# A change to a kernel

A Trainium2 kernel in raw Bass. Each change is traced through the code before it is run; then its result is given, and at the end why.

## The inputs

The reference program's inputs, by name, type and shape:

~~~text
x: float32 [1, 2048, 256]
ctx_1024: float32 [1, 1601, 256]
mask_BxSxS2_ik1: int32 [1, 2048, 1601]
L0_attn_wq: float32 [256, 256]
L0_attn_w_down: float32 [256, 128]
L0_attn_wk_up: float32 [128, 256]
L0_attn_wv_up: float32 [128, 256]
L0_attn_wo: float32 [256, 256]
L0_xattn_Wq: float32 [1024, 256]
L0_xattn_bq: float32 [1024]
L0_xattn_Wk: float32 [1024, 256]
L0_xattn_bk: float32 [1024]
L0_xattn_Wv: float32 [1024, 256]
L0_xattn_bv: float32 [1024]
L0_xattn_Wo: float32 [256, 1024]
L0_xattn_bo: float32 [256]
L0_ffn_weight: float32 [256, 256]
L0_ffn_ln_gamma: float32 [256]
L0_ffn_ln_beta: float32 [256]
~~~

## The kernel

This version passes the check below. Parts that the changes do not touch are left out, as marked.

~~~python
from contextlib import ExitStack
import concourse.bass as bass
from concourse import mybir
F32 = mybir.dt.float32
BF16 = mybir.dt.bfloat16
I32 = mybir.dt.int32
U32 = mybir.dt.uint32
ALU = mybir.AluOpType
ACT = mybir.ActivationFunctionType
AX_X = mybir.AxisListType.X
ReduceOp = bass.bass_isa.ReduceOp
P = 128
T, E = 2048, 256
EC = E // P
H, D = 16, 16
HALF = D // 2
TILES = T // P
BLK = 512
NB = T // BLK
TPB = BLK // P
PAGE = 64
G = 4
NG = H // G
VW = D + 1
LN_EPS = 1e-5
ATTN_SCALE = float(D) ** -0.5
NEG_BIG = -1e30
Q_PIECES = [0, 0, 0, 1, 1, 2]
K_PIECES = [0, 1, 2, 0, 1, 0]
TERM_ROWS = D * len(Q_PIECES)
SHIFT_ROWS = 2
STACK = TERM_ROWS + SHIFT_ROWS
# ... lines 33 to 40 left out
def banks(psum, first, n=1):
    return psum[:, first * BLK:(first + n) * BLK]
def project(nc, ctx, io, keep, psum):
    def sb(name, shape, dt=F32):
        return ctx.enter_context(nc.sbuf_tensor(name, shape, dt))
    def sem(name):
        return ctx.enter_context(nc.semaphore(name))
    x, ident, v_all = keep["x"], keep["ident"], keep["v_all"]
# ... lines 49 to 52 left out
    cos = sb("cos", [P, NB, BLK])
    sin = sb("sin", [P, NB, BLK])
# ... lines 55 to 61 left out
    xn_t = sb("xn_t", [P, EC, BLK])
    lat_t = sb("lat_t", [P, BLK])
    prod_a = sb("prod_a", [P, 4, BLK])
    prod_b = sb("prod_b", [P, 4, BLK])
    rot = sb("rot", [P, 4, BLK])
    rest = sb("rest", [P, 4, BLK])
    piece = [sb(f"piece{n}", [P, 4, BLK], BF16) for n in range(3)]
    x_bank = [banks(psum, 0), banks(psum, 1)]
    lat_bank = banks(psum, 2)
    v_bank = [banks(psum, 2), banks(psum, 3)]
    qk_bank = [[banks(psum, 4), banks(psum, 5)], [banks(psum, 6), banks(psum, 7)]]
# ... lines 73 to 76 left out
    const_ready = sem("const_ready")
# ... lines 78 to 95 left out
    with nc.Block() as block:
        @block.sync
        def _(sp):
# ... lines 99 to 103 left out
            with sp.Fori(0, NB) as tb:
                for n in range(3):
                    for u in range(4):
                        sp.wait_ge(piece_done[n], tb * 4 + u + 1)
                        dst = io["pieces"][u // 2, tb, n, u % 2].rearrange("f h t -> h f t")
                        sp.dma_start(dst, piece[n][:, u, :]).then_inc(piece_sent[n], 16)
            for n in range(3):
                sp.wait_ge(piece_sent[n], 16 * 4 * NB)
        @block.gpsimd
        def _(pool):
            nc.gpsimd.memset(ident[:, :], 0.0).then_inc(ident_ready, 1)
            nc.gpsimd.memset(minus_half[:, :], -0.5).then_inc(const_ready, 1)
            nc.gpsimd.memset(v_all[:, :, :, D:VW], 1.0).then_inc(const_ready, 1)
            nc.gpsimd.memset(keep["mask_row"][:, :], 0.0).then_inc(const_ready, 1)
            nc.gpsimd.memset(keep["ones"][:, :], 1.0).then_inc(const_ready, 1)
            pool.wait_ge(ident_ready, 1)
            nc.gpsimd.affine_select(out=ident[:, :], in_=ident[:, :], compare_op=ALU.not_equal, fill=1.0,
                                    base=0, pattern=[[-1, P]], channel_multiplier=1).then_inc(ident_ready, 1)
# ... lines 122 to 127 stand in the diff
                pool.wait_ge(var_done, tb + 1)
                nc.gpsimd.tensor_tensor(rstd[:, :], var[:, :], minus_half[:, :], ALU.pow).then_inc(rstd_done, 1)
            def rotate(tb):
                for u in range(4):
                    pool.wait_ge(prod_done, tb * 8 + 2 * u + 2)
                    pool.wait_ge(piece_done[0], tb * 4)
                    pool.wait_ge(rest_done, tb * 4)
                    op = ALU.add if u % 2 else ALU.subtract
                    nc.gpsimd.tensor_tensor(rot[:, u, :], prod_a[:, u, :], prod_b[:, u, :], op).then_inc(rot_done, 1)
                pool.wait_ge(piece_sent[2], tb * 64)
# ... lines 138 to 142 left out
            pool.wait_ge(const_ready, 6)
            norm(0)
            with pool.Fori(0, NB - 1) as tb:
# ... lines 146 to 149 left out
        def _(dve):
            def norm(tb):
# ... lines 152 to 155 left out
                dve.sem_inc(waits_met, 1)
# ... lines 157 to 160 left out
                for k in range(TPB):
                    nc.vector.tensor_scalar(xn[:, k, :], x[:, tb * TPB + k, :], mv[:, k, 0:1], rstd[:, k:k + 1],
                                            ALU.subtract, ALU.mult).then_inc(xn_ready, 1)
            def rotate(tb):
                dve.wait_ge(rot_done, tb * 4)
                for s in range(2):
                    dve.wait_ge(qk_ready, tb * 2 + s + 1)
                    even, odd = qk_bank[s]
                    for u, a, b in ((2 * s, cos, sin), (2 * s + 1, sin, cos)):
                        nc.vector.tensor_tensor(prod_a[:, u, :], even, a[:, tb, :], ALU.mult).then_inc(prod_done, 1)
                        nc.vector.tensor_tensor(prod_b[:, u, :], odd, b[:, tb, :], ALU.mult).then_inc(prod_done, 1)
# ... lines 172 to 179 left out
            with dve.Fori(0, NB - 1) as tb:
# ... lines 181 to 184 left out
        def _(act):
            for name, tile in (("cos", cos), ("sin", sin)):
                table = io[name].rearrange("f (b t) -> f (b t)", t=BLK)
                src = bass.AP(table.tensor, 0, [[0, H], [T, HALF], [1, T]])
                act.dma_start(tile[:, :, :].rearrange("p b t -> p (b t)"), src).then_inc(rope_loaded, 16)
            def project_copies(tb):
# ... lines 191 to 197 left out
                for k in range(2):
                    act.wait_ge(v_ready, tb * 2 + k + 1)
                    for n in range(2):
                        src = v_bank[k][:, n * E:(n + 1) * E].rearrange("p (h d) -> p h d", h=H)
                        nc.scalar.activation(v_all[:, tb * TPB + 2 * k + n, :, 0:D], src,
                                             ACT.Copy).then_inc(v_copied, 1)
            def cut(tb):
                for n, src, made in ((0, rot, rot_done), (1, rest, rest_done)):
                    act.wait_ge(piece_sent[n], tb * 64)
                    if n:
                        act.wait_ge(piece_done[2], tb * 4)
                    for u in range(4):
                        act.wait_ge(made, tb * 4 + u + 1)
                        nc.scalar.activation(piece[n][:, u, :], src[:, u, :], ACT.Copy).then_inc(piece_done[n], 1)
            act.wait_ge(const_ready, 3)
            project_copies(0)
            with act.Fori(0, NB - 1) as tb:
                project_copies(tb + 1)
                cut(tb)
            cut(NB - 1)
        @block.tensor
        def _(pe):
            pe.wait_ge(ident_ready, 2)
            pe.wait_ge(w_loaded, 64)
            with pe.Fori(0, NB) as tb:
                pe.wait_ge(xn_ready, tb * TPB + TPB)
                pe.wait_ge(xt_copied, tb * EC)
                for c in range(EC):
                    for k in range(TPB):
                        last = nc.tensor.transpose(x_bank[c][:, k * P:(k + 1) * P], xn[:, k, c * P:(c + 1) * P],
                                                   ident[:, :])
# ... lines 229 to 236 left out
                    last = nc.tensor.matmul(v_bank[k // 2][:, (k % 2) * E:(k % 2 + 1) * E],
                                            lat_t[:, k * P:(k + 1) * P], w_v[:, :], start=True, stop=True)
                    if k % 2:
                        last.then_inc(v_ready, 1)
                pe.wait_ge(prod_done, tb * 8)
                for n in range(2):
                    for c in range(EC):
                        last = nc.tensor.matmul(qk_bank[0][n], w_q[:, c, n::2], xn_t[:, c, :],
                                                start=c == 0, stop=c == EC - 1)
                last.then_inc(qk_ready, 1)
# ... lines 247 to 254 stand in the diff
        keys = P * (r + 1)
        per = BLK // keys
        per = per if G % per == 0 else 1
        units += [[(h + n, r, b, keys, n * keys) for n in range(per)] for h in range(0, G, per)]
    return units
def attend(nc, ctx, io, keep, psum):
    def sb(name, shape, dt=F32):
        return ctx.enter_context(nc.sbuf_tensor(name, shape, dt))
    def sem(name):
        return ctx.enter_context(nc.semaphore(name))
    ident, v_all, attn = keep["ident"], keep["v_all"], keep["attn"]
    mask_row, ones = keep["mask_row"], keep["ones"]
    q_stack = sb("q_stack", [P, NB, H, BLK], BF16)
# ... lines 268 to 286 stand in the diff
    neg_max_done = sem("neg_max_done")
    shift_done = sem("shift_done")
# ... lines 289 to 304 stand in the diff
        stream += [("unit", k, n) for n in range(len(units[b]))]
        if k:
            stream.insert(len(stream) - len(units[b]) + TURN_LAG, ("turn", k - 1, 0))
    stream.append(("turn", len(order) - 1, 0))
    def cut(k):
        if k + 2 >= len(order):
# ... lines 311 to 333 stand in the diff
        for g in range(LOOPED, NG):
            body(b, g)
    with nc.Block() as block:
        @block.sync
        def _(sp):
            def load(b):
                d = [io["pieces"][s, b] for s in range(2)]
                row = H * BLK
                for n, rows in ((0, 3), (1, 2), (2, 1)):
                    at = sum(D * Q_PIECES.count(m) for m in range(n))
                    src = bass.AP(d[0].tensor, d[0].offset + n * D * row, [[0, rows], [row, D], [1, row]])
                    dst = q_stack[at:at + D * rows, b, :, :].rearrange("p h t -> p (h t)")
                    sp.dma_start(dst, src).then_inc(stack_loaded[b], 16)
                for at, rows in ((0, 3), (3, 2), (5, 1)):
                    src = bass.AP(d[1].tensor, d[1].offset, [[row, D * rows], [1, row]])
                    dst = k_stack[D * at:D * (at + rows), b, :, :].rearrange("p h t -> p (h t)")
                    sp.dma_start(dst, src).then_inc(stack_loaded[b], 16)
            def send_shift(b, g):
                sp.wait_ge(shift_done, index(b, g) * 2 + 2)
                for n in range(SHIFT_ROWS):
                    dst = q_stack[TERM_ROWS + n:TERM_ROWS + n + 1, b, bass.ds(g * G, G), :]
                    sp.dma_start(dst, shift[:, n, :]).then_inc(shift_sent, 16)
            load(0)
            for b in range(NB):
                if b + 1 < NB:
                    load(b + 1)
                with sp.Fori(0, NG) as g:
                    send_shift(b, g)
            sp.wait_ge(shift_sent, 16 * SHIFT_ROWS * NG * NB)
        @block.gpsimd
        def _(pool):
            one_bits = 0x3F803F80
# ... lines 366 to 397 stand in the diff
                            dve.wait_ge(neg_max_done, index(b, g))
                        unit = units[b][n]
                        h, r, c, keys, _ = unit[0]
                        m = len(unit)
                        src = bank[:, 0:m * keys].rearrange("p (m k) -> p m k", m=m)
                        nc.vector.tensor_reduce(part_max[:, h:h + m, r, c:c + 1], src, axis=AX_X,
                                                op=ALU.max).then_inc(m_read, 1)
                        if n == len(units[b]) - 1:
# ... lines 406 to 412 stand in the diff
                        dve.wait_ge(shift_done, index(b, g) * 2 + 1)
                        nc.vector.tensor_tensor(shift[:, 1, :], rows, shift[:, 0, :],
# ... lines 415 to 464 stand in the diff
                            last = nc.tensor.matmul(out, q_stack[0:TERM_ROWS, b, g * G + h, r * P:(r + 1) * P],
# ... lines 466 to 531 stand in the diff
    def sem(name):
        return ctx.enter_context(nc.semaphore(name))
    x, attn, ident = keep["x"], keep["attn"], keep["ident"]
    ctx_t, w_qk, bias_c, v_out = keep["ctx_t"], keep["w_qk"], keep["bias_c"], keep["v_out"]
    x2_t, row_fill, w_tern = keep["x2_t"], keep["row_fill"], keep["w_tern"]
    wo = sb("wo", [P, EC, E])
    cw_q = sb("cw_q", [P, HC, E + 1])
    cw_k = sb("cw_k", [P, HC, E])
    cw_v = sb("cw_v", [P, HC, E])
    cw_o = sb("cw_o", [P, HC, E])
    b_k = sb("b_k", [P, HC])
# ... lines 543 to 553 left out
    attn_t = sb("attn_t", [P, EC, BLK])
# ... lines 555 to 563 left out
    a_bank = [banks(psum, 0), banks(psum, 1)]
    y_bank = [banks(psum, 2), banks(psum, 3)]
    n_bank = [banks(psum, 4), banks(psum, 5)]
    w_bank = [banks(psum, 6), banks(psum, 7)]
# ... lines 568 to 595 left out
    V_FIRST = 7
    V_PAIRS = -(-S2_TILES // 2)
    N_W = V_FIRST + V_PAIRS
    with nc.Block() as block:
        @block.sync
        def _(sp):
# ... lines 602 to 610 left out
            sp.dma_start(b_o[:, :], bass.AP(io["bo"].tensor, 0, [[0, P], [1, E]])).then_inc(cross_w_loaded, 16)
# ... lines 612 to 614 left out
        def _(pool):
# ... lines 616 to 618 left out
            def stage(tb):
                pool.wait_ge(a_ready, tb * EC)
                nc.gpsimd.tensor_copy(attn_s[:, :, :], attn[:, bass.ds(tb * TPB, TPB), :]).then_inc(staged, 1)
            def norm(tb):
# ... lines 623 to 628 left out
                tiles = x[:, bass.ds(tb * TPB, TPB), :]
                bias = row_b[:, :].unsqueeze(1).to_broadcast([P, TPB, E])
                nc.gpsimd.tensor_tensor(tiles, tiles, bias, ALU.add).then_inc(bias_added, 1)
            stage(0)
            with pool.Fori(0, NB - 1) as tb:
                stage(tb + 1)
# ... lines 635 to 639 left out
        def _(dve):
# ... lines 641 to 646 left out
            def block_of_tiles(tb):
                for k in range(2):
                    dve.wait_ge(y_ready, tb * 2 + k + 1)
                    tiles = x[:, bass.ds(tb * TPB + 2 * k, 2), :]
# ... lines 651 to 653 left out
                dve.sem_inc(waits_met, 1)
# ... lines 655 to 658 left out
                dve.sem_inc(waits_met, 1)
# ... lines 660 to 663 left out
                for k in range(TPB):
                    nc.vector.tensor_scalar(xn[:, k, :], x[:, tb * TPB + k, :], mv[:, k, 0:1], rstd[:, k:k + 1],
                                            ALU.subtract, ALU.mult).then_inc(xn_ready, 1)
                for k in range(TPB):
                    dve.wait_ge(xn_ready, tb * TPB + k + 1)
                    dve.wait_ge(dot_done, tb * TPB + k)
                    nc.vector.tensor_tensor_reduce(out=dump[:, :], in0=xn[:, k, :], in1=row_w[:, 0:E], scale=1.0,
                                                   scalar=row_w[:, E:E + 1], op0=ALU.mult, op1=ALU.add,
                                                   accum_out=dots[:, k:k + 1]).then_inc(dot_done, 1)
                dve.wait_ge(dot_done, tb * TPB + TPB)
                nc.vector.tensor_scalar(row_fill[:, bass.ds(tb * TPB, TPB)], dots[:, :], -1.0, X_FILL,
                                        ALU.mult, ALU.add).then_inc(fill_done, 1)
            rows()
            dve.wait_ge(row_done, 2)
            with dve.Fori(0, NB) as tb:
# ... lines 679 to 683 left out
            nc.vector.tensor_scalar(keep["beta"][:, :], abs_all[:, :], 1.0 / (E * E), None, ALU.mult).then_inc(limit_done, 1)
            dve.wait_ge(limit_done, 1)
            nc.vector.tensor_scalar(limit[:, 0:1], keep["beta"][:, :], FFN_EPS, 0.5, ALU.add, ALU.mult).then_inc(limit_done, 1)
            nc.vector.tensor_scalar(limit[:, 1:2], keep["beta"][:, :], FFN_EPS, -0.5, ALU.add, ALU.mult).then_inc(limit_done, 1)
# ... lines 688 to 693 left out
        def _(act):
            def out(n, dst, src):
                act.wait_ge(w_ready, n + 1)
                nc.scalar.activation(dst, src, ACT.Copy).then_inc(w_copied, 1)
# ... lines 698 to 703 left out
            for n in range(V_PAIRS):
                src = w_bank[(V_FIRST + n) % 2]
                for m in range(2):
                    j = 2 * n + m
                    if j < S2_TILES:
                        rows = P if j < S2_TILES - 1 else S2_TAIL
                        act.wait_ge(w_ready, V_FIRST + n + 1)
                        done = nc.scalar.activation(v_out[0:rows, j, :], src[0:rows, m * E:(m + 1) * E], ACT.Copy)
                done.then_inc(w_copied, 1)
# ... lines 713 to 722 left out
            with act.Fori(0, NB - 1) as tb:
# ... lines 724 to 727 left out
        def _(pe):
# ... lines 729 to 741 left out
            for e in range(HC):
                last = nc.tensor.matmul(w_bank[0][:, 0:E + 1], b_k[:, e:e + 1].to_broadcast([P, P]), cw_q[:, e, :],
# ... lines 744 to 746 left out
            for e in range(HC):
                last = nc.tensor.matmul(w_bank[1][:, 0:E], b_v[:, e:e + 1].to_broadcast([P, P]), cw_o[:, e, :],
# ... lines 749 to 757 left out
            for n in range(V_PAIRS):
# ... lines 759 to 761 left out
                for j in range(2 * n, min(2 * n + 2, S2_TILES)):
                    keys = P if j < S2_TILES - 1 else S2_TAIL
                    dst = w_bank[(V_FIRST + n) % 2][0:keys, (j % 2) * E:(j % 2 + 1) * E]
                    for c in range(EC):
                        last = nc.tensor.matmul(dst, ctx_t[:, c, j * P:j * P + keys], w_vo[:, c, :],
# ... lines 767 to 769 left out
            def output(tb):
                pe.wait_ge(staged, tb + 1)
                pe.wait_ge(a_copied, tb * EC)
                for c in range(EC):
                    for k in range(TPB):
                        last = nc.tensor.transpose(a_bank[c][:, k * P:(k + 1) * P], attn_s[:, k, c * P:(c + 1) * P],
                                                   ident[:, :])
# ... lines 777 to 799 left out
def cross(nc, ctx, io, keep, psum):
    def sb(name, shape, dt=F32):
        return ctx.enter_context(nc.sbuf_tensor(name, shape, dt))
    def sem(name):
        return ctx.enter_context(nc.semaphore(name))
    x, ident = keep["x"], keep["ident"]
# ... lines 806 to 808 left out
    zeros = sb("zeros_s2", [P, S2])
# ... lines 810 to 813 left out
    rsum = sb("rsum_x", [P, 2])
# ... lines 815 to 825 left out
    scale = sb("scale3", [P, 1])
# ... lines 827 to 832 left out
    t_bank = [banks(psum, 4), banks(psum, 5)]
# ... lines 834 to 844 left out
    exp_done = sem("exp_done3")
    t_ready = sem("t_ready3")
# ... lines 847 to 849 left out
    rsum_done = sem("rsum_done3")
# ... lines 851 to 861 left out
    def pairs(engine, body, first=None):
# ... lines 863 to 867 left out
    with nc.Block() as block:
        @block.sync
        def _(sp):
            sp.dma_start(gamma[:, :], bass.AP(io["gamma"].tensor, 0, [[0, P], [1, E]])).then_inc(rows_loaded, 16)
            sp.dma_start(beta[:, :], bass.AP(io["beta"].tensor, 0, [[0, P], [1, E]])).then_inc(rows_loaded, 16)
# ... lines 873 to 880 left out
        def _(pool):
            nc.gpsimd.memset(zeros[:, :], 0.0).then_inc(set_done, 1)
# ... lines 883 to 885 left out
            def body(i, h, last):
                if not last:
                    pool.wait_ge(t_ready, i * NCH)
# ... lines 889 to 897 left out
                nc.gpsimd.tensor_tensor(rr[:, :], ra[:, :], ra[:, :], ALU.mult).then_inc(pool_step, 1)
                pool.wait_ge(pool_step, n + 3)
                nc.gpsimd.tensor_tensor(vb[:, :], rr[:, :], mv[:, 1:2], ALU.mult).then_inc(pool_step, 1)
# ... lines 901 to 905 left out
                nc.gpsimd.tensor_tensor(scale[:, :], ra[:, :], rb[:, :], ALU.mult).then_inc(pool_step, 1)
                pool.wait_ge(xn3_done, i)
                pool.wait_ge(z_done, i + 1)
                nc.gpsimd.tensor_tensor(zg[:, :], z[:, :], gamma[:, :], ALU.mult).then_inc(zg_done, 1)
                pool.wait_ge(zg_done, i + 1)
                nc.gpsimd.tensor_tensor(x3[:, bass.ds(i, 1), :].rearrange("p o e -> p (o e)"), zg[:, :], beta[:, :], ALU.add).then_inc(xn3_done, 1)
            pool.wait_ge(rows_loaded, 32)
            nc.gpsimd.tensor_tensor(e[:, 0, :], zeros[:, :], row_fill[:, 0:1].to_broadcast([P, S2]),
                                    ALU.add).then_inc(filled, 1)
            pool.wait_ge(filled, 1)
            pairs(pool, body)
        @block.vector
        def _(dve):
            def take(i, h):
# ... lines 920 to 922 left out
                dve.sem_inc(waits_met, 1)
# ... lines 924 to 927 left out
                nc.vector.tensor_scalar(neg[:, h:h + 1], neg[:, h:h + 1], -X_SCALE, None,
                                        ALU.mult).then_inc(max_done, 1)
            def body(i, h, last):
                for n, (j, m) in enumerate(CHUNKS):
                    if n % 2:
                        rows = P if n < NCH - 1 else S2_TAIL
                        dve.wait_ge(y_ready, i)
                        dve.wait_ge(t_ready, i * NCH + n + 1)
                        nc.vector.tensor_copy(p_t[0:rows, j:j + m, :].rearrange("p j q -> p (j q)"),
                                              t_bank[1][0:rows, 0:m * P]).then_inc(t_copied_v, 1)
                if not last:
                    take(i + 1, 1 - h)
                dve.wait_ge(exp_done, i + 1)
                nc.vector.reciprocal(rsum[:, h:h + 1], esum[:, h:h + 1]).then_inc(rsum_done, 1)
                dve.wait_ge(rsum_done, i + 1)
                dve.wait_ge(y_ready, i + 1)
                nc.vector.scalar_tensor_tensor(out=x[:, i, :], in0=y_bank[:, 0:E], scalar=rsum[:, h:h + 1],
                                               in1=x[:, i, :], op0=ALU.mult, op1=ALU.add).then_inc(x_added, 1)
                dve.wait_ge(x_added, i + 1)
                dve.sem_inc(waits_met, 1)
# ... lines 948 to 950 left out
                dve.sem_inc(waits_met, 1)
# ... lines 952 to 954 left out
                nc.vector.tensor_scalar(z[:, :], x[:, i, :], mv[:, 0:1], scale[:, :],
                                        ALU.subtract, ALU.mult).then_inc(z_done, 1)
                dve.wait_ge(xn3_done, i + 1)
                nc.vector.tensor_reduce(abs_max[:, bass.ds(i, 1)], x3[:, i, :], axis=AX_X, op=ALU.max,
                                        apply_absolute_value=True).then_inc(abs_done, 1)
            take(0, 0)
            pairs(dve, body)
        @block.scalar
        def _(act):
# ... lines 964 to 968 left out
            def exponential(i, h):
                act.wait_ge(max_done, 2 * i + 2)
                nc.scalar.activation(e[:, h, :], e[:, h, :], ACT.Exp, scale=X_SCALE, bias=neg[:, h:h + 1],
                                     accum_out=esum[:, h:h + 1]).then_inc(exp_done, 1)
            def body(i, h, last):
                if not last:
                    prepare(i + 1, 1 - h)
                for n, (j, m) in enumerate(CHUNKS):
                    if n % 2 == 0:
                        act.wait_ge(y_ready, i)
                        act.wait_ge(t_ready, i * NCH + n + 1)
                        nc.scalar.activation(p_t[:, j:j + m, :].rearrange("p j q -> p (j q)"),
                                             t_bank[0][:, 0:m * P], ACT.Copy).then_inc(t_copied_a, 1)
                if not last:
                    act.wait_ge(rsum_done, i)
# ... lines 984 to 986 left out
            pairs(act, body)
        @block.tensor
        def _(pe):
            def score(i, h):
                pe.wait_ge(qc_copied, i * EC)
                for c in range(EC):
                    for k in range(EC):
                        last = nc.tensor.matmul(q_bank[:, c * P:(c + 1) * P], w_qk[:, k, c * P:(c + 1) * P],
                                                x2_t[:, k, :, :].rearrange("p b t -> p (b t)")[:, bass.ds(i * P, P)],
# ... lines 996 to 999 left out
                for c0 in range(0, S2, BLK):
                    c1 = min(c0 + BLK, S2)
# ... lines 1002 to 1005 left out
            def body(i, h, last):
                if not last:
                    score(i + 1, 1 - h)
                pe.wait_ge(exp_done, i + 1)
                for n, (j0, m) in enumerate(CHUNKS):
# ... lines 1011 to 1015 left out
                    for j in range(j0, j0 + m):
                        keys = P if j < S2_TILES - 1 else S2_TAIL
                        last_t = nc.tensor.transpose(t_bank[n % 2][0:keys, (j - j0) * P:(j - j0 + 1) * P],
                                                     e[:, h, j * P:j * P + keys], ident[:, :])
                    last_t.then_inc(t_ready, 1)
                pe.wait_ge(x_added, i)
                for n, (j0, m) in enumerate(CHUNKS):
# ... lines 1023 to 1026 left out
                    for j in range(j0, j0 + m):
                        keys = P if j < S2_TILES - 1 else S2_TAIL
                        mm = nc.tensor.matmul(y_bank[:, 0:E], p_t[0:keys, j, :], v_out[0:keys, j, :],
# ... lines 1030 to 1032 left out
            pairs(pe, body)
def feed(nc, ctx, io, keep, psum):
    def sb(name, shape, dt=F32):
        return ctx.enter_context(nc.sbuf_tensor(name, shape, dt))
    def sem(name):
        return ctx.enter_context(nc.semaphore(name))
    x, x3, ident, w_tern = keep["x"], keep["x3"], keep["ident"], keep["w_tern"]
# ... lines 1040 to 1046 left out
    xq_t = sb("xq_t", [P, EC, BLK])
    y = sb("y", [P, 2, TPB, E])
    x_bank = [banks(psum, 0), banks(psum, 1)]
    y_bank = [banks(psum, 2), banks(psum, 3)]
# ... lines 1051 to 1060 left out
    with nc.Block() as block:
        @block.sync
        def _(sp):
# ... lines 1064 to 1070 left out
        def _(pool):
# ... lines 1072 to 1074 left out
        def _(dve):
            nc.vector.tensor_reduce(top[:, :], keep["abs_max"][:, :], axis=AX_X, op=ALU.max).then_inc(top_done, 1)
            dve.wait_ge(top_everywhere, 1)
            nc.vector.reciprocal(to_q[:, :], top_all[:, :]).then_inc(factor_done, 1)
            nc.vector.tensor_tensor(back_1[:, :], top_all[:, :], keep["beta"][:, :], ALU.mult).then_inc(factor_done, 1)
            dve.wait_ge(factor_done, 2)
            nc.vector.tensor_scalar(to_q[:, :], to_q[:, :], QB, None, ALU.mult).then_inc(factor_done, 1)
            nc.vector.tensor_scalar(back[:, :], back_1[:, :], 1.0 / QB, None, ALU.mult).then_inc(factor_done, 1)
# ... lines 1083 to 1088 left out
            def add(tb):
                if tb >= 2:
                    dve.wait_ge(y_sent[tb % 2], tb // 2 * 16)
                for k in range(TPB):
                    dve.wait_ge(y_ready, tb * 2 + k // 2 + 1)
                    nc.vector.scalar_tensor_tensor(out=y[:, tb % 2, k, :], in0=y_bank[k // 2][:, (k % 2) * E:(k % 2 + 1) * E],
                                                   scalar=back[:, :], in1=x[:, tb * TPB + k, :],
                                                   op0=ALU.mult, op1=ALU.add).then_inc(y_added, 1)
# ... lines 1097 to 1102 left out
        def _(act):
            act.wait_ge(factor_done, 4)
            for tb in range(NB):
                act.wait_ge(xq_done, tb)
                nc.scalar.activation(scaled[:, :, :], x3[:, tb * TPB:(tb + 1) * TPB, :], ACT.Copy,
                                     scale=to_q[:, :]).then_inc(scaled_done, 1)
# ... lines 1109 to 1113 left out
        def _(pe):
            for tb in range(NB):
                pe.wait_ge(xq_done, tb + 1)
                pe.wait_ge(xt_copied, tb * EC)
                for c in range(EC):
                    for k in range(TPB):
                        last = nc.tensor.transpose(x_bank[c][:, k * P:(k + 1) * P], xq[:, k, c * P:(c + 1) * P],
                                                   ident[:, :])
# ... lines 1122 to 1131 left out
def build(nc, io):
    with ExitStack() as outer:
        def sb(name, shape, dt=F32):
            return outer.enter_context(nc.sbuf_tensor(name, shape, dt))
        psum = outer.enter_context(nc.psum_tensor("psum", [P, 8 * BLK], F32))
        keep = {"x": sb("x_sb", [P, TILES, E]), "ident": sb("ident", [P, P])}
        with ExitStack() as own:
            def sbo(name, shape, dt=F32):
                return own.enter_context(nc.sbuf_tensor(name, shape, dt))
            keep["attn"] = sbo("attn", [P, TILES, E])
            with ExitStack() as early:
# ... lines 1143 to 1149 stand in the diff
                with ExitStack() as ctx:
                    attend(nc, ctx, io, keep, psum)
            keep["x2_t"] = sbo("x2_t", [P, EC, NB, BLK])
            keep["row_fill"] = sbo("row_fill", [P, TILES])
            keep["ctx_t"] = sbo("ctx_t", [P, EC, S2])
            keep["w_qk"] = sbo("w_qk", [P, EC, E])
            keep["bias_c"] = sbo("bias_c", [P, EC])
            keep["v_out"] = sbo("v_out", [P, S2_TILES, E])
            keep["w_tern"] = sbo("w_tern", [P, EC, E])
            keep["beta"] = sbo("beta", [P, 1])
            keep["abs_max"] = sbo("abs_max", [P, TILES])
            with ExitStack() as ctx:
                fold(nc, ctx, io, keep, psum)
            keep["x3"] = keep["attn"]
            with ExitStack() as ctx:
                cross(nc, ctx, io, keep, psum)
            with ExitStack() as ctx:
                feed(nc, ctx, io, keep, psum)
def rope_tables():
    import numpy as np
    inv = 1.0 / 10000.0 ** (np.arange(0, D, 2, dtype=np.float32) / D)
# ... lines 1171 to 1173 left out
def kernel(x, ctx_1024, mask_BxSxS2_ik1, L0_attn_wq, L0_attn_w_down, L0_attn_wk_up, L0_attn_wv_up, L0_attn_wo,
# ... lines 1175 to 1190 left out
    io = {name: nc.dram_tensor("in_" + name, a.shape, mybir.dt.from_np(a.dtype), kind="ExternalInput").ap()
          for name, a in arrays.items()}
    io["pieces"] = nc.dram_tensor("pieces", (2, NB, 3, 2, HALF, H, BLK), BF16, kind="Internal").ap()
    io["out"] = nc.dram_tensor("out", (T, E), F32, kind="ExternalOutput").ap()
# ... lines 1195 to 1197 left out
~~~

## The check

Each version is built for the chip and then run in the instruction-level simulator with its race detector on. The run must end, and the outputs must be finite and agree with the reference within bounds. A version can fail by a data race, a semaphore race, a deadlock, NaN or inf, wrong values, a read of memory that it has not written, or a refusal by the build. The simulator fills memory that was never written with NaN and refuses most reads of bytes that still belong to an earlier tile.

## Change 1, to the kernel above

~~~diff
--- before.py
+++ after.py
@@ -122,6 +122,7 @@
             nc.gpsimd.memset(eps[:, :], LN_EPS).then_inc(const_ready, 1)
             pool.wait_ge(const_ready, 5)
             nc.gpsimd.memset(keep["mask_row"][0:1, 0:PAGE], NEG_BIG).then_inc(const_ready, 1)
+            nc.gpsimd.memset(keep["mask_row"][0:1, P:P + PAGE], NEG_BIG).then_inc(const_ready, 1)
             def norm(tb):
                 pool.wait_ge(mv_done, tb * TPB + TPB)
                 nc.gpsimd.tensor_tensor(var[:, :], mv[:, :, 1], eps[:, :], ALU.add).then_inc(var_done, 1)
@@ -247,8 +248,8 @@
                 for n in range(2):
                     last = nc.tensor.matmul(qk_bank[1][n], w_k[:, n::2], lat_t[:, :], start=True, stop=True)
                 last.then_inc(qk_ready, 1)
-TURN_LAG = 2
-AHEAD = [(10, 10), (8, 10), (12, 10), (18, 10)]
+TURN_LAG = 3
+AHEAD = [(10, 10), (14, 14), (18, 18), (24, 24)]
 def max_units(b):
     units = [[(h, r, c, BLK, 0)] for c in range(b) for r in range(TPB) for h in range(G)]
     for r in range(TPB):
@@ -268,19 +269,16 @@
     k_stack = sb("k_stack", [P, NB, H, BLK], BF16)
     v_group = sb("v_group", [P, TILES, G, VW])
     probs = sb("probs", [P, 2, G, BLK])
-    zeros = sb("zeros", [P, PAGE])
     out_t = sb("out_t", [P, NG, BLK])
     part_max = sb("part_max", [P, G, TPB, NB])
     neg_max = sb("neg_max", [P, G * TPB])
     shift = sb("shift", [G * TPB, SHIFT_ROWS, P], BF16)
-    rsum = sb("rsum", [P, NG, TPB, G])
+    rsum = sb("rsum", [P, TPB, G])
     s_bank = [banks(psum, h) for h in range(G)]
-    m_bank = [banks(psum, 4), banks(psum, 5)]
-    o_bank = banks(psum, 6)
-    t_bank = [banks(psum, n) for n in (7, 4, 5, 6)]
+    o_bank = banks(psum, 4)
+    m_bank = [banks(psum, n) for n in (5, 6, 7)]
     stack_loaded = [sem(f"stack_loaded{b}") for b in range(NB)]
     one_rows_set = sem("one_rows_set")
-    zeros_set = sem("zeros_set")
     o_cleared = sem("o_cleared")
     m_ready = sem("m_ready")
     m_read = sem("m_read")
@@ -289,16 +287,14 @@
     shift_sent = sem("shift_sent")
     s_ready = sem("s_ready")
     exp_done = sem("exp_done")
-    hidden = sem("hidden")
     v_staged = sem("v_staged")
     pv_done = sem("pv_done")
     o_copied = sem("o_copied")
-    t_ready = sem("t_ready")
+    o_turned = sem("o_turned")
     rsum_done = sem("rsum_done")
-    attn_done = sem("attn_done")
+    out_done = sem("out_done")
     units = [max_units(b) for b in range(NB)]
     steps = [TPB * (b + 1) for b in range(NB)]
-    per_m = [len(u) + 1 for u in units]
     order = [(b, g) for b in range(NB) for g in range(NG)]
     stream = []
     for k, (b, _) in enumerate(order):
@@ -311,23 +307,43 @@
             return len(stream)
         b, g = order[k + 2]
         return stream.index(("unit", k + 2, 0)) + AHEAD[b][min(g, 1)] + 1
-    def m_part(b, g):
+    parts = [stream[:cut(-1)]]
+    for k, (b, g) in enumerate(order):
+        part = stream[cut(k - 1):cut(k)]
+        done = {NG - 2: [k - 2, k - 1] + ([k - 3] if b else []), NG - 1: [k - 1]}.get(g, [])
+        for n, kk in enumerate(sorted(done)):
+            part.insert(len(part) * (n + 2) // (len(done) + 2), ("out", kk, 0))
+        parts.append(part)
+    parts.append([("out", len(order) - 1, 0)])
+    starts = [sum(len(p) for p in parts[:n]) for n in range(len(parts))]
+    part_banks = [[1 if n == len(p) - 1 and n % 3 == 0 else n % 3 for n in range(len(p))] for p in parts]
+    bank_of = sum(part_banks, [])
+    def since(n, at):
+        at += starts[n]
+        return next((d for d in range(1, at + 1) if bank_of[at - d] == bank_of[at]), None)
+    LOOPED = NG - 2
+    def entries_of(b, g):
         static = isinstance(g, int)
         k = b * NG + (g if static else 0)
-        first, last = cut(k - 1) if k >= 0 else 0, cut(k)
-        for at in range(first, last):
-            what, kk, n = stream[at]
+        for at, (what, kk, n) in enumerate(parts[k + 1]):
             if static:
-                yield what, *order[kk], n, at, m_bank[at % 2]
+                yield what, *order[kk], n, starts[k + 1] + at, since(k + 1, at), m_bank[part_banks[k + 1][at]]
             else:
-                yield what, b, g + (kk - b * NG), n, g * per_m[b] + at, m_bank[at % 2]
+                nearest = min(since(k + 1 + i, at) for i in range(LOOPED))
+                yield (what, b, g + (kk - k), n, g * len(parts[k + 1]) + (starts[k + 1] + at), nearest,
+                       m_bank[part_banks[k + 1][at]])
     def s_base(b, g):
         return g * steps[b] + NG * sum(steps[:b])
     def index(b, g):
         return g + NG * b
     def first_col(b, s):
         return max(0, s - TPB * b) * P
-    LOOPED = NG - 2
+    def following(b, g):
+        if not isinstance(g, int) or g + 1 < NG:
+            return b, g + 1
+        return (b + 1, 0) if b + 1 < NB else None
+    def chunks_before(b, g):
+        return g * (b + 1) + NG * sum(range(b + 1))
     def groups(engine, b, body):
         with engine.Fori(0, LOOPED) as g:
             body(b, g)
@@ -366,32 +382,29 @@
             def set_ones(b):
                 rows = k_stack[TERM_ROWS:STACK, b, :, :].rearrange("p h t -> p (h t)").bitcast(U32)
                 nc.gpsimd.memset(rows, one_bits).then_inc(one_rows_set, 1)
-            def group(b, g):
-                pool.wait_ge(one_rows_set, min(b + 2, NB))
-                pool.wait_ge(pv_done, s_base(b, g))
-                nc.gpsimd.tensor_copy(v_group[:, 0:steps[b], :, :],
-                                      v_all[:, 0:steps[b], bass.ds(g * G, G), :]).then_inc(v_staged, 1)
-                for s in range(TPB * b, steps[b]):
-                    pool.wait_ge(v_staged, index(b, g) + 1)
-                    pool.wait_ge(exp_done, (s_base(b, g) + s + 1) * G)
-                    col = first_col(b, s)
-                    zero = zeros[PAGE:P, :].unsqueeze(1).to_broadcast([P - PAGE, G, PAGE])
-                    nc.gpsimd.tensor_tensor(probs[PAGE:P, s % 2, :, col:col + PAGE], zero, zero,
-                                            ALU.mult).then_inc(hidden, 1)
-            nc.gpsimd.memset(zeros[:, :], 0.0).then_inc(zeros_set, 1)
-            pool.wait_ge(zeros_set, 1)
+            def stage(b, g, c):
+                nc.gpsimd.tensor_copy(v_group[:, c * TPB:(c + 1) * TPB, :, :],
+                                      v_all[:, c * TPB:(c + 1) * TPB, bass.ds(g * G, G), :]).then_inc(v_staged, 1)
             set_ones(0)
             for b in range(NB):
                 if b + 1 < NB:
-                    pool.wait_ge(hidden, NG * TPB * b)
+                    if b:
+                        pool.wait_ge(v_staged, chunks_before(b, 0))
                     set_ones(b + 1)
-                with pool.Fori(0, NG) as g:
-                    group(b, g)
+                pool.wait_ge(one_rows_set, min(b + 2, NB))
+                for c in range(b + 1):
+                    if 0 < b and c < b:
+                        pool.wait_ge(pv_done, s_base(b, 0) - steps[b - 1] + (c + 1) * TPB)
+                    stage(b, 0, c)
+                with pool.Fori(1, NG) as g:
+                    for c in range(b + 1):
+                        pool.wait_ge(pv_done, s_base(b, g) + ((c + 1) * TPB - steps[b]))
+                        stage(b, g, c)
         @block.vector
         def _(dve):
             nc.vector.memset(o_bank, 0.0).then_inc(o_cleared, 1)
             def maxima(entries):
-                for what, b, g, n, at, bank in entries:
+                for what, b, g, n, at, _, bank in entries:
                     dve.wait_ge(m_ready, at + 1)
                     if what == "unit":
                         if n == 0:
@@ -406,7 +419,7 @@
                             dve.wait_ge(m_read, at + 1)
                             nc.vector.tensor_reduce(neg_max[:, :], part_max[:, :, :, 0:b + 1], axis=AX_X, op=ALU.max,
                                                     negate=True).then_inc(neg_max_done, 1)
-                    else:
+                    elif what == "turn":
                         dve.wait_ge(shift_sent, index(b, g) * 16 * SHIFT_ROWS)
                         rows = bank[0:G * TPB, 0:P]
                         nc.vector.tensor_copy(shift[:, 0, :], rows).then_inc(shift_done, 1)
@@ -415,50 +428,52 @@
                                                 ALU.subtract).then_inc(shift_done, 1)
                         dve.wait_ge(shift_done, index(b, g) * 2 + 2)
                         dve.sem_inc(m_read, 1)
-            maxima(m_part(0, -1))
+                    else:
+                        if index(b, g):
+                            dve.wait_ge(out_done, index(b, g))
+                        view = bank.rearrange("p (r h w) -> p r h w", r=TPB, h=G)
+                        nc.vector.reciprocal(rsum[:, :, :], view[:, :, :, D]).then_inc(rsum_done, 1)
+                        dve.wait_ge(rsum_done, index(b, g) + 1)
+                        dst = attn[:, TPB * b:TPB * (b + 1), g * G * D:(g + 1) * G * D]
+                        nc.vector.tensor_tensor(dst.rearrange("p r (h d) -> p r h d", h=G), view[:, :, :, 0:D],
+                                                rsum[:, :, :].unsqueeze(3).to_broadcast([P, TPB, G, D]),
+                                                ALU.mult).then_inc(out_done, 1)
+                        dve.wait_ge(out_done, index(b, g) + 1)
+                        dve.sem_inc(m_read, 1)
+            maxima(entries_of(0, -1))
             for b in range(NB):
-                groups(dve, b, lambda b, g: maxima(m_part(b, g)))
-                for g in range(NG):
-                    dve.wait_ge(t_ready, index(b, g) + 1)
-                    view = t_bank[g].rearrange("p (r h w) -> p r h w", r=TPB, h=G)
-                    if b:
-                        dve.wait_ge(attn_done, NG * b)
-                    nc.vector.reciprocal(rsum[:, g, :, :], view[:, :, :, D]).then_inc(rsum_done, 1)
-                for g in range(NG):
-                    dve.wait_ge(rsum_done, index(b, g) + 1)
-                    view = t_bank[g].rearrange("p (r h w) -> p r h w", r=TPB, h=G)
-                    dst = attn[:, TPB * b:TPB * (b + 1), g * G * D:(g + 1) * G * D]
-                    nc.vector.tensor_tensor(dst.rearrange("p r (h d) -> p r h d", h=G), view[:, :, :, 0:D],
-                                            rsum[:, g, :, :].unsqueeze(3).to_broadcast([P, TPB, G, D]),
-                                            ALU.mult).then_inc(attn_done, 1)
+                groups(dve, b, lambda b, g: maxima(entries_of(b, g)))
+            maxima(entries_of(NB, 0))
         @block.scalar
         def _(act):
+            def step(b, g, s):
+                n = s_base(b, g) + s
+                col = first_col(b, s)
+                if not isinstance(n, int) or n >= 2:
+                    act.wait_ge(pv_done, n - 1)
+                for h in range(G):
+                    act.wait_ge(s_ready, n * G + h + 1)
+                    nc.scalar.activation(probs[:, s % 2, h, col:BLK], s_bank[h][:, col:BLK], ACT.Exp,
+                                         scale=ATTN_SCALE).then_inc(exp_done, 1)
             def group(b, g):
-                for s in range(steps[b]):
-                    n = s_base(b, g) + s
-                    col = first_col(b, s)
-                    if s >= 2:
-                        act.wait_ge(pv_done, n - 1)
-                    for h in range(G):
-                        act.wait_ge(s_ready, n * G + h + 1)
-                        nc.scalar.activation(probs[:, s % 2, h, col:BLK], s_bank[h][:, col:BLK], ACT.Exp,
-                                             scale=ATTN_SCALE).then_inc(exp_done, 1)
+                for s in range(1, steps[b]):
+                    step(b, g, s)
+                if following(b, g):
+                    step(*following(b, g), 0)
                 act.wait_ge(pv_done, s_base(b, g) + steps[b])
-                act.wait_ge(t_ready, NG * b)
+                if b:
+                    act.wait_ge(o_turned, index(b, g) - NG + 1)
                 nc.scalar.activation(out_t[:, g, :], o_bank, ACT.Copy).then_inc(o_copied, 1)
+            step(0, 0, 0)
             for b in range(NB):
-                with act.Fori(0, NG) as g:
-                    group(b, g)
+                groups(act, b, group)
         @block.tensor
         def _(pe):
             def maxima(entries):
-                for what, b, g, n, at, bank in entries:
-                    if not isinstance(at, int) or at >= 2:
-                        pe.wait_ge(m_read, at - 1)
-                    if what == "turn":
-                        pe.wait_ge(neg_max_done, index(b, g) + 1)
-                        last = nc.tensor.transpose(bank[0:G * TPB, 0:P], neg_max[:, :], ident[:, :])
-                    else:
+                for what, b, g, n, at, since_last, bank in entries:
+                    if since_last is not None:
+                        pe.wait_ge(m_read, at + (1 - since_last))
+                    if what == "unit":
                         for h, r, c, keys, col in units[b][n]:
                             out = bank[:, col:col + keys]
                             diagonal = c == b
@@ -466,66 +481,82 @@
                                                     k_stack[0:TERM_ROWS, c, g * G + h, 0:keys],
                                                     start=True, stop=not diagonal)
                             if diagonal:
-                                last = nc.tensor.matmul(out[:, keys - PAGE:keys], mask_row[0:TERM_ROWS, :],
+                                last = nc.tensor.matmul(out[:, keys - PAGE:keys], mask_row[0:TERM_ROWS, 0:P],
                                                         ones[0:TERM_ROWS, :], start=False, stop=True)
-                    last.then_inc(m_ready, 1)
+                        last.then_inc(m_ready, 1)
+                    elif what == "turn":
+                        pe.wait_ge(neg_max_done, index(b, g) + 1)
+                        nc.tensor.transpose(bank[0:G * TPB, 0:P], neg_max[:, :], ident[:, :]).then_inc(m_ready, 1)
+                    else:
+                        pe.wait_ge(o_copied, index(b, g) + 1)
+                        for r in range(TPB):
+                            last = nc.tensor.transpose(bank[:, r * P:(r + 1) * P], out_t[:, g, r * P:(r + 1) * P],
+                                                       ident[:, :])
+                        last.then_inc(m_ready, 1)
+                        pe.wait_ge(m_ready, at + 1)
+                        pe.sem_inc(o_turned, 1)
             def scores(b, g, s, h):
+                n = s_base(b, g) + s
                 col = first_col(b, s)
-                if s:
-                    pe.wait_ge(exp_done, (s_base(b, g) + s - 1) * G + h + 1)
-                nc.tensor.matmul(s_bank[h][:, col:BLK],
-                                 k_stack[0:STACK, s // TPB, g * G + h, (s % TPB) * P:(s % TPB + 1) * P],
-                                 q_stack[0:STACK, b, g * G + h, col:BLK], start=True, stop=True)\
-                    .then_inc(s_ready, 1)
+                if not isinstance(n, int) or n:
+                    pe.wait_ge(exp_done, (n - 1) * G + h + 1)
+                diagonal = s >= TPB * b
+                last = nc.tensor.matmul(s_bank[h][:, col:BLK],
+                                        k_stack[0:STACK, s // TPB, g * G + h, (s % TPB) * P:(s % TPB + 1) * P],
+                                        q_stack[0:STACK, b, g * G + h, col:BLK], start=True, stop=not diagonal)
+                if diagonal:
+                    last = nc.tensor.matmul(s_bank[h][:, col:col + PAGE], mask_row[0:TERM_ROWS, PAGE:P + PAGE],
+                                            ones[0:TERM_ROWS, :], start=False, stop=True)
+                last.then_inc(s_ready, 1)
             def weigh(b, g, s):
                 n = s_base(b, g) + s
                 col = first_col(b, s)
                 pe.wait_ge(exp_done, n * G + G)
-                if s >= TPB * b:
-                    pe.wait_ge(hidden, index(b, g) * TPB + s - TPB * b + 1)
+                if s % TPB == 0:
+                    pe.wait_ge(v_staged, chunks_before(b, g) + s // TPB + 1)
                 if s == 0:
-                    pe.wait_ge(v_staged, index(b, g) + 1)
                     pe.wait_ge(o_copied, index(b, g))
-                    pe.wait_ge(attn_done, NG * b)
                 for h in range(G):
                     last = nc.tensor.matmul(o_bank[32 * h:32 * h + VW, col:BLK], v_group[:, s, h, :],
                                             probs[:, s % 2, h, col:BLK], start=s == 0, stop=s == steps[b] - 1)
                 last.then_inc(pv_done, 1)
             def group(b, g):
-                entries = list(m_part(b, g))
-                weights = [BLK - first_col(b, s) for s in range(steps[b])]
+                entries = list(entries_of(b, g))
+                pairs = [((b, g), s) for s in range(1, steps[b])]
+                if following(b, g):
+                    pairs.append((following(b, g), 0))
+                weights = [BLK - first_col(where[0], s) for where, s in pairs]
                 done = 0
-                if entries and b:
-                    pe.wait_ge(attn_done, NG * b)
-                pe.wait_ge(shift_sent, (index(b, g) + 1) * 16 * SHIFT_ROWS)
-                for s in range(steps[b]):
+                for i, (where, s) in enumerate(pairs):
+                    if s == 0:
+                        due = max([done] + [n + 1 for n, e in enumerate(entries) if e[0] == "turn"])
+                        maxima(entries[done:due])
+                        done = due
+                        pe.wait_ge(shift_sent, (index(*where) + 1) * 16 * SHIFT_ROWS)
                     for h in range(G):
-                        scores(b, g, s, h)
-                        due = len(entries) * (sum(weights[:s]) + weights[s] * (h + 1) / (G + 1)) // sum(weights)
+                        scores(*where, s, h)
+                        due = len(entries) * (sum(weights[:i]) + weights[i] * (h + 1) / (G + 1)) // sum(weights)
                         maxima(entries[done:int(due)])
-                        done = int(due)
-                    if s:
-                        weigh(b, g, s - 1)
-                    due = len(entries) * sum(weights[:s + 1]) // sum(weights)
+                        done = max(done, int(due))
+                    weigh(b, g, s - 1 if s else steps[b] - 1)
+                    due = len(entries) * sum(weights[:i + 1]) // sum(weights)
                     maxima(entries[done:due])
-                    done = due
-                weigh(b, g, steps[b] - 1)
+                    done = max(done, due)
+                if not following(b, g):
+                    weigh(b, g, steps[b] - 1)
             pe.wait_ge(o_cleared, 1)
             pe.wait_ge(stack_loaded[0], 96)
-            maxima(m_part(0, -1))
+            maxima(entries_of(0, -1))
+            pe.wait_ge(one_rows_set, 1)
+            pe.wait_ge(shift_sent, 16 * SHIFT_ROWS)
+            for h in range(G):
+                scores(0, 0, 0, h)
             for b in range(NB):
-                pe.wait_ge(one_rows_set, b + 1)
                 if b + 1 < NB:
+                    pe.wait_ge(one_rows_set, b + 2)
                     pe.wait_ge(stack_loaded[b + 1], 96)
                 groups(pe, b, group)
-                for g in range(NG):
-                    pe.wait_ge(o_copied, index(b, g) + 1)
-                    if g:
-                        pe.wait_ge(m_read, cut(index(b, NG - 1)))
-                    for r in range(TPB):
-                        last = nc.tensor.transpose(t_bank[g][:, r * P:(r + 1) * P], out_t[:, g, r * P:(r + 1) * P],
-                                                   ident[:, :])
-                    last.then_inc(t_ready, 1)
+            maxima(entries_of(NB, 0))
 def fold(nc, ctx, io, keep, psum):
     def sb(name, shape, dt=F32):
         return ctx.enter_context(nc.sbuf_tensor(name, shape, dt))
@@ -1143,7 +1174,7 @@
                 def sbe(name, shape, dt=F32):
                     return early.enter_context(nc.sbuf_tensor(name, shape, dt))
                 keep["v_all"] = sbe("v_all", [P, TILES, H, VW])
-                keep["mask_row"] = sbe("mask_row", [P, P], BF16)
+                keep["mask_row"] = sbe("mask_row", [P, P + PAGE], BF16)
                 keep["ones"] = sbe("ones", [P, PAGE], BF16)
                 with ExitStack() as ctx:
                     project(nc, ctx, io, keep, psum)
~~~

### Trace

1. Hunks in order.
- Pool setup: one extra memset of `mask_row[0:1, P:P+PAGE]` to NEG_BIG, incrementing `const_ready`.
- `TURN_LAG` 3, `AHEAD` larger.
- `attend` buffers: `zeros` removed, `rsum` shrunk to one slot; `o_bank` is bank 4, `m_bank` banks 5, 6, 7; `t_bank`, `zeros_set`, `hidden`, `t_ready`, `attn_done` removed; `o_turned`, `out_done` added.
- `parts`, `part_banks`, `since`, `entries_of`, `following`, `chunks_before` replace `m_part`.
- Pool: V staged per chunk of TPB tiles; no masking multiply.
- Vector: "out" entries inside the maxima stream.
- Scalar: step (group+1, 0) runs before the current group's `o_copied`.
- Tensor: "out" entries, diagonal mask matmul in `scores`, step 0 of the next group pipelined.
- `mask_row` widened to [P, P+PAGE].

2. `const_ready`. Increments before: minus_half, v_all, mask_row, ones, eps = 5, then one = 6. Now 7. Pool's `pool.wait_ge(const_ready, 5)` precedes the two writes of NEG_BIG, so the full memset has landed. `pool.wait_ge(const_ready, 6)` before `norm(0)` is met by six of the seven. Can a wait be met by different increments? All come from Pool. The sixth and seventh are both on Pool with no wait between; the same engine increments them in its queue order, as the first five already do at `act.wait_ge(const_ready, 3)`. The last memset completes before the block's end barrier; consumers sit in another Block. Closes, provided a Block ends with a barrier.

3. Mask contents. `mask_row` row 0: columns 0..63 = -1e30, 64..127 = 0, 128..191 = -1e30. Max use: lhsT `mask_row[.., 0:P]` gives output partitions (queries) 0..63 masked for keys 64..127 of the last 128. Right. Scores use: lhsT `mask_row[0:96, PAGE:P+PAGE]`, columns 64..191, M = 128 key partitions: 0..63 get 0, 64..127 get -1e30. Output columns `col:col+PAGE` are the first 64 queries. So keys 64..127 are hidden from queries 0..63, the same region that the removed multiply zeroed. exp(0.25·(-1e30)) = 0. The full score already holds a shift; adding -1e30 is finite. BF16 lhsT and rhs `ones` BF16, K = 96 for both. The group: `start=True, stop=not diagonal`, then start=False on a subset of columns of the same bank: bits are set, so it accumulates (Trainium skill, PSUM page). Legal.

4. SBUF: `mask_row` grows 128 B, `rsum` and `zeros` shrink. Small; `zeros` gave back 256 B.

5. Banks. s 0..3, o 4, m 5..7. Does the old `o_bank` lane need clearing? `memset(o_bank)` precedes `pe.wait_ge(o_cleared, 1)`. PV writes partitions 32h..32h+16; the rest stay zero. First PV matmul per head has start=True at s=0 with col 0 (b=0: s=0 col 0; b>0 col 0). Four heads are four quadrants. Fine.

6. `parts`. LOOPED = 2, order has 16 groups. `parts[0]=stream[:cut(-1)]`; `cut(-1)` uses order[1] = (0,1): index of unit (1,0) plus AHEAD[0][1]+1 = 11. Units of b=0: r=0: keys 128, per 4, one unit; r=1: 256, per 2, two units; r=2: 384, 512//384 = 1, four; r=3: four. Total 11. At k=1 the turn 0 goes 3 after the start of group 1's units (`len - 11 + 3`). Stream: u0×11, u1[0..2], turn0, u1[3..10], u2[0..2], turn1, ... The unit (1,0) is at 11, cut(-1)=22: entries 0..21 include turn0 at 14. Period is 12. cut(0) = index u2[0] + 11 = 23+11 = 34. Part for k=0: 22..33 (12 entries): u1[9]? Position of u1[n], n≥3, is 12+n, so 22 is u1[10], then u2 0..2, turn1 at 26, u2 3..9. Turn1 is in part k=0, as the pipelined next step requires. Good.

7. Does every part with k hold turn k+1? b=1 units: 4·4=16 whole plus 11 = 27; (14,14): group 1's part covers through unit 14 of k+2; the turn k+1 sits after three units of k+2, inside. Boundary k=2: order[4]=(1,0), AHEAD[1][0]=14, unit index +15; turn 3 after 3 units. k=14: cut returns len(stream), k=13: order[15] = (3,3), +25; turn 14 at unit 3. k=14 part holds the rest and the final turn 15. k=15 is empty apart from outs. Good; the group before (b,g) always has turn.

8. Looped parts must match for g=0 and g=1. For b, parts k=4b and 4b+1: contents from cut(k-1) to cut(k). For b=1: cut(3)= unit(5,0)+AHEAD[1][1]+1, cut(4)=unit(6,0)+15, cut(5)=unit(7,0)+15. All g≥1, so `min(g,1)`=1. Lengths: per 28 each. Equal, kinds equal with kk-k the same. Outs exist only at g = NG-2, NG-1, static groups. For b=0: cut(-1) uses order[1], cut(0) order[2], cut(1) order[3]: equal 12 each. For the `at` formula: `g*len + starts + at`, starts taken at k=4b. Consistent. Banks: `n % 3` with last adjusted if n%3==0; part of equal length gives the same banks. Good.

9. Out counts. For b=0: g=2 (k=2): outs k-2=0, k-1=1; g=3 (k=3): [2]. b=1: k=6: [3,4,5]; k=7: [6]. b=3: k=15: [14]; final [15]. All in order 0..15. Is insertion order safe? `len*(n+2)//(len(done)+2)`: for 12 entries, n=0 → 6, len 13 n=1 → 13*3//4=9. Ordered. Part k=15: empty list, one entry: 0. At k=15, `part_banks` with len 1: n=0 is last and 0%3==0 → bank index 1. Final part likewise index 1; `since` counts 1, so it waits the previous.

10. `since` across parts: distance to the last entry using that bank, so the wait is `m_read >= at + 1 - d`, exactly the earlier user (position at-d, count at-d+1). For the loops the nearest over i = 0, 1 gives a stronger wait; nearest ≥1, waiting at most m_read ≥ at, fine as Vector reads in order. m_read is incremented once per entry: unit by the reduce, turn and out by `sem_inc` after waiting. Does the `sem_inc` on Vector race with an earlier reduce's increment? A sequencer increment can fire before an earlier reduce completes. For "turn", a wait on `m_read >= at+1` precedes at the last unit only; the turn sits three units of the next group later. The Vector's `dve.wait_ge(shift_done, 2i+2)` waits for a later Vector op, so the FIFO-completed earlier reduces are done. For out the same with `out_done`. Closed by these waits.

11. Reduce write overlap: `part_max` unit 0 waits `neg_max_done` index. unchanged. `neg_max` overwritten by group k+1's reduce while the turn k transpose must have read it: turn k precedes the last unit of k+1 in the stream, and Vector's waits on m_ready cover it. Fine.

12. Vector out: `rsum` one slot, write after previous tensor_tensor read: `out_done >= index`. Reads of PSUM bank: `reciprocal` one PSUM input; `tensor_tensor` in0 PSUM, in1 SBUF. In the loop no outs. The bank layout: `out_t[:, g, r*P..]` transposed gives [queries, 128] per r; `h w` with w=32, column D the sum. Correct. Garbage columns are zero from the memset. `attn` g is int in static entries: `order[kk]` gives ints, even for k=2, as static. Good.

13. `m_ready` and `o_turned`: after out, `pe.wait_ge(m_ready, at+1)` then `sem_inc(o_turned)`. Scalar waits `o_turned >= index-NG+1` before overwriting `out_t[:, g]`: group (b,g) overwrites group index-4, out count index-3. Right. Is `m_ready` only from PE: waits by Vector `at+1`, unambiguous.

Deadlock check: for (1,0), index 4 requires o_turned ≥1; out 0 in part 2. (1,2) index 6 needs 3: out 2 in part 3. (1,3) needs out 3, which is in part k=6. PE part 6 precedes Scalar's o_copied of 7. Good. For b=1 g=3's out 6 in part 7 needs o_copied 7 times: group 6's copy, needing pv of group 6, done in PE group 6. In part 6: outs 3, 4, 5; o_copied for group 5 needs `o_turned >= 2`, satisfied by part 2. Out 5 in part 6 needs copy 5, whose pv precedes. Scalar reaches the copy of 5 after step(6,0), whose scores PE issued in group 5. Good. In part 2 k=2: out 1 needs copy 1, fine.

14. Scalar to PE: `scores` step n waits exp ≥ (n-1)·G+h+1: s_bank read by the previous step. probs slot is `s % 2`; steps per group multiples of 4, so parity continues across groups; Scalar waits pv_done ≥ n-1 for n≥2, i.e. step n-2 done. Symbolic n in loop for b=0,g=0: n≥1; step 1 waits pv_done ≥ 0. Fine; `n` symbolic at g=0: first s=1, not negative. For `weigh(b,g,last)` after `scores(next,0)`: PE order scores n+1, weigh n. Scalar exp n+1 waits pv n-1. No cycle.

15. o_bank: weigh s=0 waits `o_copied >= index`. Scalar copies group k after step(k+1,0), which needs s_ready of scores(k+1,0), issued before weigh(k,last). Then PE weigh(k+1,0) waits copy. No cycle. `following` in loop: g symbolic gives (b, g+1), g+1 ≤ 2. Fine.

16. Shift: `shift_sent >= (index+1)*32` after turns forced. Sync `send_shift` for group k+1 overwrites `q_stack` rows of its own (b, g), not yet read. Vector's `shift` overwrite waits shift_sent for index. Maxima use rows 0..95 only, disjoint from 96..97. Queue: sync loop sequence `load(b+1)` before shifts of b; shift of (1,0) needed by PE in group (0,3), sits after load(2). No PE dependency. `stack_loaded[b+1]` waited before groups b: part of b=0 g=2 holds units of (1,0), g=3 of (1,1). Within reach ≤ k+2; the (1,0) scores use k_stack b=1 ones, `one_rows_set >= b+2` waited. Good.

17. Pool `set_ones(b+1)`: at b≥1 waits v_staged only, Pool's own. one_rows_set waits min(b+2, NB). The removed `hidden` was a throttle. Do ones rows 96..97 of block b+1 meet other accesses? Loads write rows 0..95. Memset start partition 96, two rows. fine.

18. v_group staging: chunk c of group (b,g) overwrites chunk c of the previous group; for g≥1 the wait is `s_base + (c+1)*TPB - steps[b]`: previous group's first (c+1)·4 steps. Right. For g=0: `if 0<b and c<b`: previous group has steps[b-1]=4b, chunks 0..b-1. Right; chunk b is new. PE `v_staged >= chunks_before(b,g)+s//TPB+1`: NG·sum(range(b+1)): b=1: 4·(0+1)=4; b=2: 4·3=12. Right. Same-engine order of v_staged increments: Pool completes in queue order per instruction; consecutive copies on the same Pool core slices. Does the counter race? Chunk c+1's increment cannot precede c's, since an instruction completes when all cores signal and each core is in order. Closes.

19. `s_base` symbolic minus/plus operations: the parentheses keep constants combined. `at + (1 - since_last)` at part k: first looped with at≥22. For parts[0], since None for the first three. A register-valued wait is fine.

20. Bank conflicts: o_bank 4: memset first, PE, then Scalar copy, waits ordered. m_bank adjacent entries: the last of each part avoids index 0 so that the next part's first differs; length 12: n=11 → 2; fine. If length ≡1, n%3==0 → 1, previous n-1 is 2. Fine for correctness anyway.

21. PE maxima "out" read of `out_t` after o_copied; transposing F32 into F32 PSUM with ident F32. Bank regions each transposed carry start flags within one bank, overwriting, nothing accumulates. After `attend`, final waits: sync shift_sent; Vector's out_done wait. Units use `diagonal` start=True per h in one bank: second head's start=True clears bits, but the first head's group is closed. Same as the former.

22. Forecast: no fault found. The riskiest new access is the reuse of `out_t[:, g]` and the V chunks, closed by `act.wait_ge(o_turned, index(b, g) - NG + 1)` and the `pv_done` waits before `stage`. Residual risk: the race detector over the unguarded `m_read` increment by `sem_inc`, closed in step 10.

Verdict before the run: it passes the check (chance of passing: 80 in 100).

### Result

The version passed the check.

## Why change 1 passed

A near version failed with a data race:

~~~text
RaceCondition: Serialization hazard (Pool instruction with Q7 core 0 writing SBUF partitions 96-111 then Pool instruction with Q7 core 6 writing SBUF partitions 96-111): the earlier instruction is Pool instruction #56 and engine Pool is only synchronized with Pool instructions through #54 when the current instruction issues; two Q7 cores both reading, or both writing, the same 16 SBUF partitions at the same time can corrupt data and hang the Pool engine (seen on trn2 hardware). Make the Pool engine wait for the earlier instruction's completion before it issues the current one.
Earlier instruction:
[cut]
~~~

From that version to this one:

~~~diff
--- before.py
+++ after.py
@@ -250,5 +250,5 @@
                 last.then_inc(qk_ready, 1)
 TURN_LAG = 3
-AHEAD = [(10, 10), (8, 10), (12, 10), (18, 10)]
+AHEAD = [(10, 10), (14, 14), (18, 18), (24, 24)]
 def max_units(b):
     units = [[(h, r, c, BLK, 0)] for c in range(b) for r in range(TPB) for h in range(G)]
@@ -389,5 +389,8 @@
             for b in range(NB):
                 if b + 1 < NB:
+                    if b:
+                        pool.wait_ge(v_staged, chunks_before(b, 0))
                     set_ones(b + 1)
+                pool.wait_ge(one_rows_set, min(b + 2, NB))
                 for c in range(b + 1):
                     if 0 < b and c < b:
@@ -527,4 +530,7 @@
                 for i, (where, s) in enumerate(pairs):
                     if s == 0:
+                        due = max([done] + [n + 1 for n, e in enumerate(entries) if e[0] == "turn"])
+                        maxima(entries[done:due])
+                        done = due
                         pe.wait_ge(shift_sent, (index(*where) + 1) * 16 * SHIFT_ROWS)
                     for h in range(G):
@@ -532,9 +538,9 @@
                         due = len(entries) * (sum(weights[:i]) + weights[i] * (h + 1) / (G + 1)) // sum(weights)
                         maxima(entries[done:int(due)])
-                        done = int(due)
+                        done = max(done, int(due))
                     weigh(b, g, s - 1 if s else steps[b] - 1)
                     due = len(entries) * sum(weights[:i + 1]) // sum(weights)
                     maxima(entries[done:due])
-                    done = due
+                    done = max(done, due)
                 if not following(b, g):
                     weigh(b, g, steps[b] - 1)
@@ -542,4 +548,5 @@
             pe.wait_ge(stack_loaded[0], 96)
             maxima(entries_of(0, -1))
+            pe.wait_ge(one_rows_set, 1)
             pe.wait_ge(shift_sent, 16 * SHIFT_ROWS)
             for h in range(G):
~~~

The easiest place to break is on Pool. `set_ones` writes `k_stack[TERM_ROWS:STACK, ...]`, two rows starting at partition 96 (16 · 6). Counting from the operand's start partition, core 0 writes them. `stage` copies into all partitions of `v_group`, so core 6 writes 96-111. The two tiles share no bytes; the hazard is two cores on one 16-partition slice.

The rule comes from the message. The Trainium skill's GPSIMD page adds that consecutive Pool instructions are no barrier between cores.

`pool.wait_ge(one_rows_set, min(b + 2, NB))` holds the copies until every memset issued so far has completed: 2, 3, 4, 4 for b = 0 to 3. `pool.wait_ge(v_staged, chunks_before(b, 0))` guards the other direction: 4 for b = 1 and 12 for b = 2, all earlier copies.

The near version lacks both lines. Its message, core 0 then core 6 on 96-111, fits a memset followed by a copy, likely `set_ones(1)` and the first `stage`. The reverse order was not run.

The old kernel was protected by the same `one_rows_set` wait, and by `pool.wait_ge(hidden, NG * TPB * b)` behind the earlier copies and masking.

On a chip. No chip run of this version is shown, and a pass in the simulator leaves that open.

The trace in hindsight. The forecast was right, but no step decided it: the Pool core hazard was never tested. Step 17 came nearest and closed it with a guess.
- Step 17, "The removed `hidden` was a throttle": false. It also held `set_ones(b + 1)` until earlier Pool copies and masking had completed; the `v_staged` wait takes that place.
- Step 17, "fine": rows 96 and 97 were checked for bytes only. Core 0 writes them, while core 6 of each copy writes 96-111; the two waits make this safe.
- Step 9, "For 12 entries": the first part given two outs, k = 2, holds 16 (46 to 61). The outs go in at 8 and 12, still in order.
- Step 7, "through unit 14 of k+2": counted from 0, as the code counts units, the part ends at unit 13, because one of the 15 entries from that group's first unit on is the turn. The turn is still inside, so the conclusion stands.

The pass settles step 10's `m_read` doubt for the simulator. Step 2 rests on a Block ending with a barrier, a guess.

To carry over. When a rewrite mixes, within one Block, Pool instructions with different start partitions, count the cores from each operand's start and check that a completion wait or an explicit drain separates, in both directions, two instructions whose different cores both read or both write one 16-partition slice, even in different tiles.
